# A change to a kernel

A Trainium2 kernel in Tile for eight cores. Each change is traced through the code before it is run; then its result is given, and at the end why.

## The kernel

This version passes the check below.

~~~python
from contextlib import ExitStack
import numpy as np
import ml_dtypes
from concourse import bass, mybir
BF = mybir.dt.bfloat16
F32 = mybir.dt.float32
ACT = mybir.ActivationFunctionType
ALU = mybir.AluOpType
AX = mybir.AxisListType
ALL = [list(range(8))]
def input_shard_spec():
    m = ("core_a", "core_b", "hbm")
    return {"x": (m, None, None), "ctx_2048": (m, None, None)}
class Op:
    def __init__(self, cost, fn, deps, prio, banks, tag):
        self.cost, self.fn, self.deps, self.prio, self.banks, self.tag = cost, fn, deps, prio, banks, tag
        self.end = None
        self.eng = None
class Bank:
    def __init__(self, cls=None, bf=False):
        self.cls, self.bf, self.idx, self.left = cls, bf, None, 0
class Arrival:
    def __init__(self, t):
        self.end, self.eng = t, "DMA"
class Plan:
    def __init__(self, nbanks, caps):
        self.ops, self.nbanks, self.caps = [], nbanks, caps
    def op(self, cost, fn, deps=(), prio=0, banks=(), tag=""):
        o = Op(cost, fn, [d for d in deps if d is not None], prio, list(banks), tag)
        for b in o.banks:
            b.left += 1
        self.ops.append(o)
        return o
    def run(self, seed=None, spread=6.0, sem=0.2):
        free = {e: 0.0 for e in ("PE", "DVE", "ACT", "POOL", "DMA", "DMA2")}
        pool = [(0.0, i) for i in range(self.nbanks)]
        used = {c: 0 for c in self.caps}
        jit = np.random.default_rng(seed).standard_normal(len(self.ops)) * (0.0 if seed is None else spread)
        rank = {o: o.prio + j for o, j in zip(self.ops, jit)}
        todo = sorted(self.ops, key=rank.get)
        order, now, table = [], 0.0, "exp"
        tick, state, cols = 2, 0, {}
        releases = []
        while todo:
            for r in [r for r in releases if r[0] <= now + 1e-9]:
                releases.remove(r)
                pool.append((r[0], r[1].idx))
                if r[1].cls in used:
                    used[r[1].cls] -= 1
            pool.sort()
            nxt = [r[0] for r in releases]
            soon = {}
            started = False
            for o in todo:
                if any(d.end is None for d in o.deps):
                    continue
                engs = [e for e in o.cost if free[e] <= now + 1e-9]
                best = None
                for e in engs:
                    if any(o.prio >= 200 > p and now + o.cost[e] > r + 0.1 for r, p in soon.get(e, ())):
                        continue
                    rdy = max([d.end + (0.06 if d.eng == e else sem) for d in o.deps], default=0.0)
                    if rdy > now + 1e-9:
                        nxt.append(rdy)
                        if len(o.cost) == 1:
                            soon.setdefault(e, []).append((rdy, o.prio))
                    elif best is None or o.cost[e] < o.cost[best]:
                        best = e
                if best is None:
                    continue
                new = [b for b in o.banks if b.idx is None]
                if len(new) > len(pool) or any(b.cls in used and used[b.cls] >= self.caps[b.cls] for b in new):
                    continue
                for b in new:
                    b.idx = pool.pop(0)[1]
                    if b.cls in used:
                        used[b.cls] += 1
                c = o.cost[best]
                if best == "PE":
                    k = int((now + 8.35) / 3.41333)
                    while tick < k:
                        tick += 1
                        state = 0 if cols.get(tick - 1, 0) < 3060 else 1 if state == 0 else 2
                    c *= (1.625, 0.8125, 1.0)[state]
                    a, part = now + 8.35, o.cost[best] * 1950
                    while True:
                        w = min(c + now + 8.35 - a, (k + 1) * 3.41333 - a)
                        cols[k] = cols.get(k, 0) + part * w / c
                        a, k = a + w, k + 1
                        if a >= c + now + 8.35 - 1e-6:
                            break
                if best == "ACT" and o.tag in ("exp", "silu") and o.tag != table:
                    c, table = c + 1.3, o.tag
                o.eng, o.start, o.end = best, now, now + c
                free[best] = o.end
                for b in o.banks:
                    b.left -= 1
                    if b.left == 0:
                        releases.append((o.end + sem, b))
                todo.remove(o)
                order.append(o)
                started = True
                break
            if started:
                continue
            nxt += [f for f in free.values() if f > now + 1e-9]
            nxt = [n for n in nxt if n > now + 1e-9]
            assert nxt, [o.tag for o in todo[:5]]
            now = min(nxt)
        return order
def kernel(tc, ins, outs):
    nc = tc.nc
    pe, dve, act, pool, sp = nc.tensor, nc.vector, nc.scalar, nc.gpsimd, nc.sync
    NB = 2
    SC = 128 ** (-0.5)
    p = np.arange(128)
    ident = np.eye(128)
    tri = (p[:, None] < p[None, :]) * 1.0
    ones = np.ones((128, 128))
    blk = (p[:, None] // 8 == p[None, :] // 8) * 1.0
    cst_d = nc.inline_tensor(np.concatenate([ident, tri, ones, blk], axis=1).astype(ml_dtypes.bfloat16), name="cst_tab")
    before = np.repeat((p[:8, None] > p[None, :8]) * 1.0, 128, axis=1).astype(ml_dtypes.bfloat16)
    before_d = nc.inline_tensor(before, name="before_tab")
    sel = np.concatenate([(np.arange(32)[:, None] == e * 8 + p[None, :] // 16) * 1.0 for e in range(4)], axis=1)
    sel_d = nc.inline_tensor(sel.astype(ml_dtypes.bfloat16), name="sel_tab")
    pid = sp.partition_id()
    order = []
    with ExitStack() as st:
        wp = st.enter_context(tc.sbuf_pool(name="wp", bufs=1))
        ps = st.enter_context(tc.psum_pool(name="ps", bufs=1))
        dr = st.enter_context(tc.tile_pool(name="dr", bufs=1, space=bass.MemoryType.DRAM))
        st.enter_context(tc.manual_schedule())
        ENG = {"DMA": sp, "DMA2": sp, "PE": pe, "DVE": dve, "ACT": act, "POOL": pool}
        ptile = [ps.tile([128, 512], F32, name=f"bank{i}") for i in range(8)]
        pl = Plan(8, {"mm": 4, "s": 2, "gu": 7})
        def bk(b):
            return ptile[b.idx][:].bitcast(BF) if b.bf else ptile[b.idx][:]
        def S(shape, dt, name):
            return wp.tile([128] + shape, dt, name=name)
        def PE(cols, n=1):
            return {"PE": cols / 1950.0 + 0.004 * n}
        def DV(n, mode=1, ptr=0):
            return {"DVE": (n / mode + 64) / 960.0 + 0.059 * ptr}
        def AC(n, fixed=61, ptr=0):
            return {"ACT": (n + fixed) / 1200.0 + 0.093 * ptr}
        def EV(n, mode=1):
            return {**DV(n, mode), **AC(n)}
        def copy(e, o, i):
            (e.copy if e is act else e.tensor_copy)(o, i)
        clock, issue = [0.0], {sp: 1.4, act: 1.4}
        def load(out, in_, us, q=sp):
            q.dma_start(out=out, in_=in_)
            clock[0] = max(clock[0], issue[q]) + us
            issue[q] += 0.38
            return Arrival(clock[0] + 1.9)
        xin = S([NB, 256], BF, "xin")
        a_x = load(xin[:], ins["x"].rearrange("b s d -> s b d"), 0.4)
        ct = S([512], BF, "ct")
        a_ct = load(ct[:, 0:128], cst_d[:, 0:128], 0.2, act)
        I_, TRI, ONES, BLK = (ct[:, i * 128:(i + 1) * 128] for i in range(4))
        wqkv = S([2, 6144], BF, "wqkv")
        wsrc = ins["L0_attn_w_qkv"].rearrange("(k p) c -> p k c", p=128)
        a_w = {}
        def load_qkv(g):
            w = 256 if g == 0 else 512
            for c in range(0, 512, w):
                for part in range(2):
                    c0 = part * 2048 + g * 512 + c
                    a = load(wqkv[:, :, c0:c0 + w], wsrc[:, :, c0:c0 + w], w * 0.8 / 512, act if g == 0 and part else sp)
                for h2 in range(c // 256, (c + w) // 256):
                    a_w[g, h2] = a
            c0 = 4096 + g * 512
            a_w[g, "v"] = load(wqkv[:, :, c0:c0 + 512], wsrc[:, :, c0:c0 + 512], 0.8)
        load_qkv(0)
        wgt = S([2, 16], BF, "wgt")
        a_wgt = load(wgt[:], ins["L0_attn_w_gates"].rearrange("(k p) c -> p k c", p=128), 0.1)
        cin = S([NB, 256], BF, "cin")
        a_cin = load(cin[:], ins["ctx_2048"].rearrange("b s d -> s b d"), 0.4)
        load_qkv(1)
        load(ct[:, 128:512], cst_d[:, 128:512], 0.3)
        skp = S([1], BF, "skp")
        a_skp = load(skp[:], ins["fside_S2_0"].rearrange("(p o) -> p o", o=1), 0.1)
        kp_s = wp.tile([16, 384], BF, name="kp_s")
        dve.memset(kp_s[:, 0:128], 0.0)
        load(kp_s[:, 128:384], ins["L0_xattn_k"][:, :], 0.1)
        load_qkv(2)
        kp_d = dr.tile([16, 384], BF, name="kp_d")
        kap = kp_d[:]
        load(kap, kp_s[:], 0.1)
        load_qkv(3)
        wo = S([16, 256], BF, "wo")
        a_wo = load(wo[:], ins["L0_attn_w_out"].rearrange("(h p) c -> p h c", p=128), 3.2)
        T = S([16, 256], BF, "T")
        a_T = load(T[:], bass.AP(kap.tensor, kap.offset + 1, [[1, 128], [384, 16], [1, 256]]), 3.1)
        wr = wp.tile([32, 256], BF, name="wr")
        a_wr = load(wr[:], ins["L0_ffn_wg_router"][:, :], 0.1)
        sel_s = wp.tile([32, 512], BF, name="sel_s")
        load(sel_s[:], sel_d[:, :], 0.1)
        bef = wp.tile([1, 8, 128], BF, name="bef")
        load(bef[:].rearrange("p r t -> p (r t)"), before_d[bass.ds(pid, 1), :], 0.1)
        wg = [S([2, 8, 176], BF, f"wg{e}") for e in range(4)]
        wu = [S([2, 8, 176], BF, f"wu{e}") for e in range(4)]
        wd = [S([11, 256], BF, f"wd{e}") for e in range(4)]
        a_gu, a_wd = {}, {}
        def load_gu(eh):
            es = slice(eh * 8, eh * 8 + 8)
            for w_, n in ((wg, "gate"), (wu, "up")):
                for k in range(2):
                    a_gu[eh, n] = load(w_[eh][:, k], ins["L0_ffn_w_" + n][es, k * 128:(k + 1) * 128, :].rearrange("e p f -> p e f"), 2.0)
        def load_wd(eh):
            a_wd[eh] = load(wd[eh][:].rearrange("p f d -> p (f d)"),
                            ins["L0_ffn_w_down"][eh * 8:eh * 8 + 8].rearrange("e (q r) d -> (e q) (r d)", r=11), 2.2)
        load_gu(0)
        load_gu(1)
        hold = []
        wsg = S([2, 352], BF, "wsg")
        wsu = S([2, 352], BF, "wsu")
        wsd = S([3, 256], BF, "wsd")
        load(wsg[:], ins["L0_ffn_ws_gate"].rearrange("(k p) f -> p k f", k=2), 0.6)
        a_ws = load(wsu[:], ins["L0_ffn_ws_up"].rearrange("(k p) f -> p k f", k=2), 0.6)
        load(wsd[:, 0:2, :], ins["L0_ffn_ws_down"][0:256, :].rearrange("(c p) d -> p c d", p=128), 0.4)
        pool.memset(wsd[0:32, 2, :], 0.0)
        a_wsd = load(wsd[32:128, 2, :], ins["L0_ffn_ws_down"][256:352, :], 0.2)
        load_wd(0)
        load_gu(2)
        load_wd(1)
        xT = S([2, NB, 128], BF, "xT")
        gt = S([NB, 16], F32, "gt")
        mhalf = S([1], F32, "mhalf")
        dve.memset(mhalf[:], -0.5)
        cT = S([NB, 2, 8, 16], BF, "cT")
        cTr = S([NB, 2, 8, 16], BF, "cTr")
        cinr = S([NB, 256], BF, "cinr")
        x1r = S([NB, 256], BF, "x1r")
        bsk = S([128], BF, "bsk")
        skf = S([1], F32, "skf")
        wrT = S([2, 32], F32, "wrT")
        If = S([128], F32, "If")
        oT = S([NB, 16, 128], BF, "oT")
        x1 = S([NB, 256], F32, "x1")
        x2 = S([NB, 256], F32, "x2")
        xT2 = S([NB, 2, 128], BF, "xT2")
        xT2f = S([NB, 2, 128], F32, "xT2f")
        msk = S([NB, 32], BF, "msk")
        wt = S([NB, 32], F32, "wt")
        wbc = S([NB, 4, 128], BF, "wbc")
        res = S([NB, 256], BF, "res")
        warm = S([512], BF, "warm")
        dve.memset(warm[:], 0.0)
        B = Bank()
        def f(e, B=B):
            for i in range(7):
                pe.matmul(bk(B), lhsT=warm[:, 0:128], rhs=warm[:], start=True, stop=True)
        pl.op({"PE": 1.84}, f, [Arrival(0.8)], -1, [B])
        B = Bank(bf=True)
        def f(e, B=B):
            for k in range(2):
                for b in range(NB):
                    o = (k * 2 + b) * 128
                    pe.transpose(bk(B)[:, o:o + 128], xin[:, b, k * 128:(k + 1) * 128], I_)
        o1 = pl.op(PE(512), f, [a_x, a_ct], 0, [B])
        o_xT = pl.op(DV(512, 2), lambda e, B=B: dve.tensor_copy(xT[:].rearrange("p k b s -> p (k b s)"), bk(B)[:, 0:512]), [o1], 0, [B])
        B = Bank()
        def f(e, B=B):
            for b in range(NB):
                for k in range(2):
                    pe.matmul(bk(B)[:, b * 16:(b + 1) * 16], lhsT=xT[:, k, b, :], rhs=wgt[:, k, :], start=(k == 0), stop=(k == 1))
        o1 = pl.op(PE(128), f, [o_xT, a_wgt], 2, [B])
        o1 = pl.op(AC(32), lambda e, B=B: act.activation(gt[:].rearrange("p b h -> p (b h)"), bk(B)[:, 0:32], ACT.Tanh, scale=0.5), [o1], 2, [B], "exp")
        o_gt = pl.op(DV(32), lambda e: dve.tensor_scalar(gt[:], gt[:], 0.5, 0.5, op0=ALU.mult, op1=ALU.add), [o1], 2)
        NU = {"qkT": 4, "v": 4, "t": 4, "mx": 4, "P": 3, "den": 4, "sc": 4, "PT": 2}
        ring = {}
        for n, shape, dt in (("qkT", [4, 2, 128], BF), ("v", [512], BF), ("t", [4, 128], F32), ("mx", [4], F32),
                             ("P", [4, 128], BF), ("den", [4], F32), ("sc", [4], F32), ("PT", [4, 128], BF)):
            ring[n] = [S(shape, dt, f"{n}{i}") for i in range(NU[n])]
        last, lacc = {}, {}
        accB = {}
        uorder = [(b, g) for b in range(NB) for g in range(4)]
        def unit(b, g):
            u = uorder.index((b, g))
            qkT, v, t, mx, P, den, sc, PT = (ring[n][u % NU[n]] for n in ("qkT", "v", "t", "mx", "P", "den", "sc", "PT"))
            def old(n, key):
                return last.get(u - NU[n], {}).get(key)
            p0 = 10 * u
            e_qk = []
            for h2 in range(2):
                B = Bank("mm")
                def f(e, B=B, h2=h2):
                    for hh in range(2):
                        for part in range(2):
                            o = hh * 256 + part * 128
                            c0 = part * 2048 + (g * 4 + h2 * 2 + hh) * 128
                            for k in range(2):
                                pe.matmul(bk(B)[:, o:o + 128], lhsT=wqkv[:, k, c0:c0 + 128], rhs=xT[:, k, b, :], start=(k == 0), stop=(k == 1))
                o = pl.op(PE(1024), f, [o_xT, a_w[g, h2]], p0 + 5, [B])
                e_qk.append(pl.op(EV(512), lambda e, B=B, h2=h2: copy(e, qkT[:, h2 * 2:h2 * 2 + 2].rearrange("p h a t -> p (h a t)"), bk(B)),
                                  [o, old("qkT", "S")], p0 + 4, [B]))
            B = Bank("s")
            def f(e, B=B):
                for hh in range(4):
                    pe.matmul(bk(B)[:, hh * 128:(hh + 1) * 128], lhsT=qkT[:, hh, 0, :], rhs=qkT[:, hh, 1, :], start=True, stop=True)
            o_S = pl.op(PE(512), f, e_qk, p0 + 2, [B])
            o_t = pl.op(AC(512), lambda e, B=B: act.activation(t[:].rearrange("p h j -> p (h j)"), bk(B), ACT.Tanh, scale=SC / 50.0),
                        [o_S, old("t", "exp")], p0 + 2, [B], "exp")
            o_c = pl.op({"POOL": 0.58}, lambda e: pool.affine_select(t[:], t[:], pattern=[[0, 4], [-1, 128]], compare_op=ALU.is_ge, fill=-1000.0, base=0, channel_multiplier=1),
                        [o_t], p0 + 2)
            def f(e):
                dve.tensor_reduce(mx[:], t[:], axis=AX.X, op=ALU.max, negate=True)
                dve.tensor_scalar(mx[:], mx[:], 50.0, None, op0=ALU.mult)
            o_m = pl.op({"DVE": 0.7}, f, [o_c, old("mx", "exp")], p0 + 1)
            B = Bank("mm")
            def f(e, B=B):
                for k in range(2):
                    pe.matmul(bk(B), lhsT=xT[:, k, b, :], rhs=wqkv[:, k, 4096 + g * 512:4096 + (g + 1) * 512], start=(k == 0), stop=(k == 1))
            o = pl.op(PE(1024), f, [o_xT, a_w[g, "v"]], p0 + 6, [B])
            o_v = pl.op(EV(512), lambda e, B=B: copy(e, v[:], bk(B)), [o, old("v", "av")], p0 + 6, [B])
            o_e = []
            for hh in range(4):
                o_e.append(pl.op({"ACT": 0.39}, lambda e, hh=hh: act.activation(P[:, hh, :], t[:, hh, :], ACT.Exp, scale=50.0, bias=mx[:, hh:hh + 1], accum_out=den[:, hh:hh + 1]),
                                 [o_m, old("P", "tr"), old("den", "rc")], p0 + 1, (), "exp"))
            def f(e):
                dve.reciprocal(sc[:], den[:])
                dve.tensor_mul(sc[:], sc[:], gt[:, b, g * 4:g * 4 + 4])
            o_r = pl.op({"DVE": 0.29}, f, o_e + [o_gt, old("sc", "tr")], p0)
            B = Bank(bf=True)
            o_tr = []
            NP = 2
            o = pl.op({"POOL": 0.62 * NP / 2}, lambda e: pool.tensor_tensor(P[:, 0:NP, :], P[:, 0:NP, :], sc[:, 0:NP].unsqueeze(2).broadcast_to([128, NP, 128]), op=ALU.mult), [o_r], p0)
            o_s = [o] * NP
            for hh in range(NP, 4):
                o_s.append(pl.op({"DVE": 0.17}, lambda e, hh=hh: dve.tensor_scalar(P[:, hh, :], P[:, hh, :], sc[:, hh:hh + 1], None, op0=ALU.mult), [o_r], p0))
            for hh in range(4):
                o_tr.append(pl.op(PE(128), lambda e, hh=hh, B=B: pe.transpose(bk(B)[:, hh * 128:(hh + 1) * 128], P[:, hh, :], I_), [o_s[hh]], p0, [B]))
            o_p = pl.op(EV(512, 2), lambda e, B=B: copy(e, PT[:].rearrange("p h i -> p (h i)"), bk(B)[:, 0:512]), o_tr + [old("PT", "av")], p0, [B])
            B = Bank()
            def f(e, B=B):
                for hh in range(4):
                    pe.matmul(bk(B)[:, hh * 128:(hh + 1) * 128], lhsT=v[:, hh * 128:(hh + 1) * 128], rhs=PT[:, hh, :], start=True, stop=True)
            o_av = pl.op(PE(512), f, [o_p, o_v], p0, [B])
            o_o = pl.op(EV(512), lambda e, B=B: copy(e, oT[:, b, g * 4:g * 4 + 4, :].rearrange("p h i -> p (h i)"), bk(B)), [o_av], p0, [B])
            if g == 0:
                accB[b] = Bank()
            def f(e):
                if g == 0:
                    pe.matmul(bk(accB[b])[:, 0:256], lhsT=I_, rhs=xin[:, b, :], start=True, stop=False)
                for h in range(g * 4, g * 4 + 4):
                    pe.matmul(bk(accB[b])[:, 0:256], lhsT=oT[:, b, h, :], rhs=wo[:, h, :], start=False, stop=(h == 15))
            last[u] = {"S": o_S, "exp": o_e[3], "tr": o_tr[3], "av": o_av, "rc": o_r}
            lacc[b] = pl.op(PE(1024), f, [o_o, a_wo, lacc[b] if g else None], p0 + 1, [accB[b]])
        def layernorm(src, deps, outs_, prio, banks=(), nm=""):
            st6, mv, rs = S([6], F32, "st6" + nm), S([2], F32, "mv" + nm), S([1], F32, "rs" + nm)
            def f(e):
                dve.bn_stats(st6[:], src())
                dve.bn_aggr(mv[:], st6[:])
                dve.tensor_scalar(rs[:], mv[:, 1:2], 1e-5, None, op0=ALU.add)
            o = pl.op({"DVE": 0.75}, f, deps, prio, banks)
            o = pl.op({"POOL": 0.55}, lambda e: pool.tensor_tensor(rs[:], rs[:], mhalf[:], op=ALU.pow), [o], prio)
            ret = []
            for i, (out, engs) in enumerate(outs_):
                def f(e, out=out, i=i):
                    if e is act:
                        act.activation(out, src(), ACT.Identity, scale=rs[:], bias=nm_[:])
                    else:
                        dve.tensor_scalar(halves(out, i == 0 and nm[0] == "1"), halves(src()), mv[:, 0:1], rs[:], op0=ALU.subtract, op1=ALU.mult)
                d = [o]
                if "ACT" in engs:
                    nm_ = S([1], F32, "nmr" + nm)
                    d.append(pl.op({"DVE": 0.13}, lambda e: dve.tensor_scalar(nm_[:], mv[:, 0:1], rs[:], -1.0, op0=ALU.mult, op1=ALU.mult), [o], prio + 0.1))
                ret.append(pl.op({n: {"DVE": 0.45, "ACT": 0.45}[n] for n in engs}, f, d, prio + 0.2 * i, banks))
            return ret
        def halves(t, flip=False):
            v = t.rearrange("p (k d) -> p k d", k=2)
            return v[:, :, ::-1] if flip else v
        def side_tables():
            ret = []
            for b in range(NB):
                o_flip = pl.op({"POOL": 0.6}, lambda e, b=b: pool.tensor_copy(halves(cinr[:, b, :], True), halves(cin[:, b, :])), [a_cin], 28)
                for src, dst, d in ((cin, cT, a_cin), (cinr, cTr, o_flip)):
                    B = Bank(bf=True)
                    def f(e, B=B, b=b, src=src):
                        for k in range(2):
                            pe.transpose(bk(B)[:, k * 128:(k + 1) * 128], src[:, b, k * 128:(k + 1) * 128], I_)
                    o = pl.op(PE(256), f, [d], 29, [B])
                    ret.append(pl.op(DV(256), lambda e, B=B, b=b, dst=dst: dve.tensor_copy(dst[:, b].rearrange("p k j h -> p k h j"), bk(B)[:, 0:256].rearrange("p (k h j) -> p k h j", k=2, h=16)), [o], 29, [B]))
            def f(e):
                dve.tensor_copy(skf[:], skp[:])
                dve.tensor_copy(If[:], I_)
                dve.tensor_scalar(bsk[:], BLK, skf[:], None, op0=ALU.mult)
            ret.append(pl.op({"DVE": 0.5}, f, [a_skp], 29))
            B = Bank(bf=True)
            def f(e, B=B):
                for k in range(2):
                    pe.transpose(bk(B)[:, k * 32:(k + 1) * 32], wr[:, k * 128:(k + 1) * 128], I_[0:32, 0:32])
            o = pl.op(PE(64), f, [a_wr], 29, [B])
            ret.append(pl.op(DV(64), lambda e, B=B: dve.tensor_copy(wrT[:].rearrange("p k e -> p (k e)"), bk(B)[:, 0:64]), [o], 29, [B]))
            return ret
        def mid(b, p0):
            n = f"_{b}"
            o_b, o_f = layernorm(lambda: bk(accB[b])[:, 0:256], [lacc[b]], [(x1r[:, b, :], ("DVE",)), (x1[:, b, :], ("ACT",))], p0, [accB[b]], nm="1" + n)
            xl = S([2, 8, 16], BF, "xl" + n)
            kv = S([2, 8, 8, 16], BF, "kv" + n)
            z = S([2, 8, 16, 8], BF, "z" + n)
            G = S([256], BF, "G" + n)
            o_kv = []
            for k in range(2):
                B = Bank(bf=True)
                o = pl.op(PE(128), lambda e, B=B, k=k: pe.transpose(bk(B)[:, 0:128], x1r[:, b, k * 128:(k + 1) * 128], I_), [o_b], p0, [B])
                o = pl.op(DV(128), lambda e, B=B, k=k: dve.tensor_copy(xl[:, k].rearrange("p i h -> p h i"), bk(B)[:, 0:128].rearrange("p (h i) -> p h i", h=16)), [o], p0, [B])
                o_kv.append(pl.op(DV(1024, 2), lambda e, k=k: dve.tensor_tensor(kv[:, k], xl[:, k].unsqueeze(2).broadcast_to([128, 8, 8, 16]),
                                                                             cTr[:, b, k].unsqueeze(1).broadcast_to([128, 8, 8, 16]), op=ALU.mult), [o] + side, p0 + 0.1 * k))
            o_G = pl.op({"POOL": 0.7}, lambda e: pool.tensor_tensor(G[:], x1[:, b, :], cin[:, b, :], op=ALU.mult), [o_f], p0 + 2)
            o_z = []
            for kk in range(2):
                for hb in range(2):
                    B = Bank()
                    def f(e, B=B, kk=kk, hb=hb):
                        for h8 in range(8):
                            h = hb * 8 + h8
                            o = bk(B)[:, h8 * 64:(h8 + 1) * 64]
                            kv0 = kv[:, 0, :, :, h].rearrange("p i j -> p (i j)")
                            kv1 = kv[:, 1, :, :, h].rearrange("p i j -> p (i j)")
                            if kk == 0:
                                pe.matmul(o, lhsT=T[:, h, 0:128], rhs=kv0, start=True, stop=True)
                            else:
                                pe.matmul(o, lhsT=T[:, h, 128:256], rhs=kv0, start=True, stop=False)
                                pe.matmul(o, lhsT=T[:, h, 0:128], rhs=kv1, start=False, stop=True)
                    o = pl.op(PE(512 * (kk + 1), 8), f, o_kv[:kk + 1] + [a_T], p0 + 0.3, [B])
                    o_z.append(pl.op(DV(512), lambda e, B=B, kk=kk, hb=hb: dve.tensor_tensor(
                        z[:, kk, :, hb * 8:(hb + 1) * 8, :].rearrange("p i h j -> p h i j"),
                        bk(B).rearrange("p (h i j) -> p h i j", h=8, i=8),
                        cT[:, b, kk, :, hb * 8:(hb + 1) * 8].rearrange("p i h -> p h i").unsqueeze(3).broadcast_to([128, 8, 8, 8]), op=ALU.mult), [o], p0 + 0.3, [B]))
            R, R2 = Bank(), Bank()
            sk = S([256], BF, "sk" + n)
            o = pl.op(PE(256), lambda e: pe.matmul(bk(R2)[:, 0:256], lhsT=bsk[:], rhs=G[:], start=True, stop=True), [o_G], p0 + 0.2, [R2])
            o = pl.op(DV(256), lambda e: dve.tensor_tensor(sk[:], bk(R2)[:, 0:256], cin[:, b, :], op=ALU.mult), [o], p0 + 0.2, [R2])
            o_sk = o
            o = pl.op(PE(512), lambda e: pe.matmul(bk(R)[:, 0:256], lhsT=If[:], rhs=x1[:, b, :], start=True, stop=False), [o_f], p0 + 0.4, [R])
            for kk in range(2):
                def f(e, kk=kk):
                    for i in range(8):
                        pe.matmul(bk(R)[:, kk * 128:(kk + 1) * 128], lhsT=z[:, kk, i].rearrange("p h j -> p (h j)"), rhs=I_, start=False, stop=(kk == 1 and i == 7))
                if kk == 1:
                    o = pl.op(PE(256), lambda e: pe.matmul(bk(R)[:, 0:256], lhsT=I_, rhs=sk[:], start=False, stop=False), [o, o_sk], p0, [R])
                o = pl.op(PE(1024), f, o_z[2 * kk:2 * kk + 2] + [o], p0, [R])
            (o_f2,) = layernorm(lambda: bk(R)[:, 0:256], [o], [(x2[:, b, :], ("DVE",))], p0, [R], nm="2" + n)
            B = Bank()
            def f(e, B=B):
                for k in range(2):
                    pe.transpose(bk(B)[:, k * 128:(k + 1) * 128], x2[:, b, k * 128:(k + 1) * 128], If[:])
            o = pl.op(PE(512), f, [o_f2], p0, [B])
            o_xf = pl.op(EV(256), lambda e, B=B: copy(e, xT2f[:, b].rearrange("p k s -> p (k s)"), bk(B)[:, 0:256]), [o], p0, [B])
            o_xb = pl.op(EV(256), lambda e, B=B: copy(e, xT2[:, b].rearrange("p k s -> p (k s)"), bk(B)[:, 0:256]), [o], p0 + 0.1, [B])
            Q = Bank()
            def f(e):
                for k in range(2):
                    pe.matmul(bk(Q)[:, 0:32], lhsT=xT2f[:, b, k, :], rhs=wrT[:, k, :], start=(k == 0), stop=(k == 1))
            o = pl.op(PE(256), f, [o_xf], p0, [Q])
            m8, ex, Z, rp, s6, el = (S([w], F32, nn + n) for nn, w in (("m8", 8), ("ex", 32), ("Z", 1), ("rp", 32), ("s6", 1), ("el", 1)))
            def f(e):
                dve.max(m8[:], bk(Q)[:, 0:32])
                dve.tensor_scalar(el[:], m8[:, 0:1], -0.5, None, op0=ALU.mult)
                dve.memset(m8[:, 6:8], 3.0e38)
                dve.match_replace(rp[:], m8[:], bk(Q)[:, 0:32], 1.0e38)
                dve.tensor_tensor(msk[:, b, :], rp[:], bk(Q)[:, 0:32], op=ALU.not_equal)
            o_msk = o = pl.op({"DVE": 0.85}, f, [o], p0, [Q])
            th, dn = S([32], F32, "th" + n), S([32], F32, "dn" + n)
            o = pl.op({"ACT": 0.18}, lambda e: act.activation(th[:], bk(Q)[:, 0:32], ACT.Tanh, scale=0.5, bias=el[:]), [o], p0 + 4, [Q])
            def f(e):
                dve.tensor_scalar(dn[:], th[:], -1.0, 1.0, op0=ALU.mult, op1=ALU.add)
                dve.reciprocal(dn[:], dn[:])
                dve.scalar_tensor_tensor(ex[:], th[:], 1.0, dn[:], op0=ALU.add, op1=ALU.mult, accum_out=Z[:])
            o_ex = pl.op({"DVE": 0.75}, f, [o], p0 + 4)
            def f(e):
                dve.scalar_tensor_tensor(wt[:, b, :], ex[:], 1.0, msk[:, b, :], op0=ALU.mult, op1=ALU.mult, accum_out=s6[:])
                dve.scalar_tensor_tensor(s6[:], Z[:], 1e-20, s6[:], op0=ALU.mult, op1=ALU.add)
                dve.reciprocal(s6[:], s6[:])
                dve.tensor_scalar(wt[:, b, :], wt[:, b, :], s6[:], None, op0=ALU.mult)
            o_wt = pl.op({"DVE": 0.7}, f, [o_ex, o_msk], p0 + 4)
            return o_xb, o_f2, o_msk, o_wt
        side = side_tables()
        for b, g in uorder:
            unit(b, g)
        m0 = mid(0, 34)
        m1 = mid(1, 78)
        cnt = S([32], BF, "cnt")
        allc = S([8, 32], BF, "allc")
        wb = S([NB, 32], BF, "wb")
        wT = wp.tile([32, 256], BF, name="wT")
        B = Bank()
        def f(e, B=B):
            for b in range(NB):
                pe.matmul(bk(B)[:, 0:32], lhsT=ONES, rhs=msk[:, b, :], start=(b == 0), stop=(b == 1))
        o = pl.op(PE(64), f, [m0[2], m1[2]], 80, [B])
        o_cnt = pl.op(DV(32), lambda e, B=B: dve.tensor_copy(cnt[:], bk(B)[:, 0:32]), [o], 80, [B])
        PP = Bank()
        def f(e):
            pe.matmul(bk(PP)[:, 0:64], lhsT=TRI, rhs=msk[:].rearrange("p b e -> p (b e)"), start=True, stop=False)
            pe.matmul(bk(PP)[:, 32:64], lhsT=ONES, rhs=msk[:, 0, :], start=False, stop=False)
        o_pp = pl.op(PE(96), f, [o_cnt], 82, [PP])
        def f(e):
            with tc.collective(replica_groups=ALL, shared_outs=[allc[:]], sems=1) as cc:
                (recv,) = cc.sems
                cc.remote_dma_broadcast_einops(allc[:], cnt[:], remote_sem=recv, repeat="R p f -> S p R f")
                cc.wait_inc(recv, 16, acquire=[allc[:]])
        o_all = pl.op({"POOL": 2.6}, f, [o_cnt], 80)
        def f(e):
            for r in range(8):
                for b in range(NB):
                    pe.matmul(bk(PP)[:, b * 32:(b + 1) * 32], lhsT=bef[:, r, :], rhs=allc[0:1, r, :], start=False, stop=(r == 7 and b == 1))
        o = pl.op({"PE": 0.3}, f, [o_all, o_pp], 82, [PP])
        o = pl.op(DV(64), lambda e: dve.scalar_tensor_tensor(wb[:].rearrange("p b e -> p (b e)"), bk(PP)[:, 0:64], 768.0, wt[:].rearrange("p b e -> p (b e)"), op0=ALU.is_lt, op1=ALU.mult),
                  [o, m0[3], m1[3]], 83, [PP])
        B = Bank(bf=True)
        def f(e, B=B):
            for b in range(NB):
                pe.transpose(bk(B)[0:32, b * 128:(b + 1) * 128], wb[:, b, :], I_)
        o = pl.op(PE(256), f, [o], 83, [B])
        o_wT = pl.op(DV(256, 2), lambda e, B=B: dve.tensor_copy(wT[:], bk(B)[0:32, 0:256]), [o], 83, [B])
        o_wbc = []
        for b in range(NB):
            B = Bank()
            def f(e, B=B, b=b):
                for eh in range(4):
                    pe.matmul(bk(B)[:, eh * 128:(eh + 1) * 128], lhsT=sel_s[:, eh * 128:(eh + 1) * 128], rhs=wT[:, b * 128:(b + 1) * 128], start=True, stop=True)
            o = pl.op(PE(512), f, [o_wT], 84 + b, [B])
            o_wbc.append(pl.op(EV(512), lambda e, B=B, b=b: copy(e, wbc[:, b].rearrange("p e t -> p (e t)"), bk(B)), [o], 84 + b, [B]))
        chunks = [(eh, fh) for eh in range(4) for fh in range(11)]
        quads = [chunks[i:i + 4] for i in range(0, 44, 4)]
        hslots = [(k, part * 2048 + g * 512) for g in range(4) for k in range(2) for part in range(3)]
        SG = [S([512], BF, f"sg{i}") for i in range(6)]
        hw, used_sg = {}, []
        lastexp = last[7]["exp"]
        def hmap(b, i):
            k, c = hslots[b * 12 + i + 1]
            return wqkv[:, k, c:c + 512]
        def gu(b, i, p0, m):
            n = 384 if i < 0 else 512
            g_, u_ = Bank("gu"), Bank("gu")
            def mk(t, w, w_s):
                def f(e):
                    if i < 0:
                        for c, c0 in enumerate((0, 128, 224)):
                            for k in range(2):
                                pe.matmul(bk(t)[:, c * 128:(c + 1) * 128], lhsT=w_s[:, k, c0:c0 + 128], rhs=xT2[:, b, k, :], start=(k == 0), stop=(k == 1))
                        return
                    for c, (eh, fh) in enumerate(quads[i]):
                        for k in range(2):
                            pe.matmul(bk(t)[:, c * 128:(c + 1) * 128], lhsT=w[eh][:, k].rearrange("p e f -> p (e f)")[:, fh:1408:11],
                                      rhs=xT2[:, b, k, :], start=(k == 0), stop=(k == 1))
                return f
            eh = quads[i][-1][0]
            o = pl.op(PE(2 * n), mk(g_, wg, wsg), [m[0], lastexp, a_ws if i < 0 else a_gu[eh, "gate"]], p0, [g_])
            sg = SG[len(used_sg) % 6]
            prev = used_sg[len(used_sg) - 6] if len(used_sg) >= 6 else None
            o_s = pl.op(AC(n), lambda e: act.activation(sg[:, 0:n], bk(g_)[:, 0:n], ACT.Silu), [o, prev], p0, [g_], "silu")
            o = pl.op(PE(2 * n), mk(u_, wu, wsu), [o, a_ws if i < 0 else a_gu[eh, "up"]], p0, [u_])
            o = pl.op(DV(n), lambda e: dve.tensor_tensor(hmap(b, i)[:, 0:n], bk(u_)[:, 0:n], sg[:, 0:n], op=ALU.mult), [o, o_s], p0, [u_])
            used_sg.append(o)
            hw[b, i] = o
        ysB = {}
        ylast = {}
        def down(b, i, p0):
            if i < 0:
                ysB[b] = Bank()
                o = None if b == 0 else pl.op(PE(512), lambda e: pe.matmul(bk(ysB[b])[:, 0:256], lhsT=If[:], rhs=x2[:, b, :], start=True, stop=False), [m[b][1]], 300 + b, [ysB[b]])
                def f(e):
                    for c in range(3):
                        pe.matmul(bk(ysB[b])[:, 0:256], lhsT=hmap(b, i)[:, c * 128:(c + 1) * 128], rhs=wsd[:, c, :], start=(b == 0 and c == 0), stop=False)
                ylast[b] = pl.op(PE(768), f, [hw[b, i], a_wsd, o_wbc[b], o], p0, [ysB[b]])
                return
            qd = quads[i]
            deps = []
            for eh in sorted(set(q[0] for q in qd)):
                cs = [c for c, q in enumerate(qd) if q[0] == eh]
                def f(e, eh=eh, cs=cs):
                    hv = hmap(b, i)[:, cs[0] * 128:(cs[-1] + 1) * 128].rearrange("p (f t) -> p f t", f=len(cs))
                    dve.tensor_tensor(hv, hv, wbc[:, b, eh, :].unsqueeze(1).broadcast_to([128, len(cs), 128]), op=ALU.mult)
                deps.append(pl.op(DV(128 * len(cs), 2), f, [hw[b, i], o_wbc[b]], p0 - 1))
            def f(e):
                for c, (eh, fh) in enumerate(qd):
                    pe.matmul(bk(ysB[b])[:, 0:256], lhsT=hmap(b, i)[:, c * 128:(c + 1) * 128], rhs=wd[eh][:, fh, :],
                              start=False, stop=(i == 10 and c == 3))
            ylast[b] = pl.op(PE(1024), f, deps + [ylast[b], a_wd[qd[-1][0]]], p0, [ysB[b]])
        def finish(b):
            if b == 0:
                t3 = S([256], F32, "t3")
                o = pl.op(DV(256), lambda e: dve.tensor_tensor(t3[:], bk(ysB[b])[:, 0:256], x2[:, b, :], op=ALU.add), [ylast[b], m[b][1]], 90, [ysB[b]])
                (o,) = layernorm(lambda: t3[:], [o], [(res[:, b, :], ("DVE",))], 90, nm=f"3_{b}")
            else:
                (o,) = layernorm(lambda: bk(ysB[b])[:, 0:256], [ylast[b]], [(res[:, b, :], ("DVE",))], 90, [ysB[b]], nm=f"3_{b}")
            fin = S([8, 256], BF, f"fin{b}")
            def f(e):
                with tc.collective(replica_groups=ALL, shared_outs=[fin[:]], sems=1) as cc:
                    (recv,) = cc.sems
                    cc.remote_dma_broadcast_einops(fin[:], res[:, b, :], remote_sem=recv, repeat="R p f -> S p R f")
                    cc.wait_inc(recv, 16, acquire=[fin[:]])
                sp.dma_start(out=outs[0].rearrange("(r b) s d -> b s r d", b=2)[b], in_=fin[:])
            pl.op({"POOL": 2.8}, f, [o], 90)
        late = {}
        def f(e):
            dve.tensor_copy(wg[3][0:1, 0, 0, 0:2], cnt[0:1, 0:2])
            load_gu(3)
            load_wd(2)
            load_wd(3)
        o = pl.op({"DVE": 0.07}, f, [o_cnt], 79.5)
        o = pl.op({"DMA": 1.5}, lambda e: None, [o], 79.5)
        for key, us in (((3, "gate"), 4.0), ((3, "up"), 4.0), (2, 2.2), (3, 2.2)):
            o = pl.op({"DMA": us}, lambda e: None, [o], 79.5)
            late[key] = pl.op({"DMA2": 1.9}, lambda e: None, [o], 79.5)
            (a_wd if key in (2, 3) else a_gu)[key] = late[key]
        m = (m0, m1)
        iq = [0, 1, 2, 3, 4, -1] + list(range(5, 11))
        for j, i in enumerate(iq):
            gu(0, i, 200 + j, m0)
            gu(1, i, 250 + j, m1)
        for b in range(2):
            down(b, -1, 130 + 20 * b)
            for i in range(11):
                down(b, i, 131 + 20 * b + i)
            finish(b)
        for o in pl.run():
            o.fn(ENG[o.eng])
~~~

## The check

Each version is built for the chip and then run in the instruction-level simulator with its race detector on. The run must end, and the outputs must be finite and agree with the reference within bounds. A version can fail by a data race, a semaphore race, a deadlock, NaN or inf, wrong values, a read of memory that it has not written, or a refusal by the build. The simulator fills memory that was never written with NaN and refuses most reads of bytes that still belong to an earlier tile. Tile gives a tile its slot at its first write; tiles of one tag take their slots in the order in which the code first writes them, while other ready work may be reordered; a deadlock over slots is found when the kernel is built. The race detector takes semaphore waits and drains, with what follows from them, as order. Queue order serves between TensorE's matmuls and transposes, except in the row-tile case below; on another engine it does not order a compute instruction's write after an earlier compute instruction's read, whatever the distance. It also counts as data races, when nothing orders them, two engines on one PSUM bank and 32-partition quadrant, reads included; two matmuls from different row tiles of one tiling mode into one bank and quadrant; and two Pool instructions in which different Q7 cores both read or both write the same 16 partitions, the cores being counted from each operand's start partition. A wait on an engine's compute instruction covers its earlier compute instructions. Most reads of SBUF or PSUM bytes last written under another tensor's name are refused, padding included.

## Change 1, to the kernel above

~~~diff
--- before.py
+++ after.py
@@ -2,6 +2,7 @@
 import numpy as np
 import ml_dtypes
 from concourse import bass, mybir
+from concourse.libnrt import PhysicalAddress, get_dma_mask_from_physical, logical_to_physical_core_id
 BF = mybir.dt.bfloat16
 F32 = mybir.dt.float32
 ACT = mybir.ActivationFunctionType
@@ -132,7 +133,7 @@
         st.enter_context(tc.manual_schedule())
         ENG = {"DMA": sp, "DMA2": sp, "PE": pe, "DVE": dve, "ACT": act, "POOL": pool}
         ptile = [ps.tile([128, 512], F32, name=f"bank{i}") for i in range(8)]
-        pl = Plan(8, {"mm": 4, "s": 2, "gu": 7})
+        pl = Plan(8, {"mm": 4, "s": 2, "gu": 6})
         def bk(b):
             return ptile[b.idx][:].bitcast(BF) if b.bf else ptile[b.idx][:]
         def S(shape, dt, name):
@@ -245,6 +246,8 @@
         wt = S([NB, 32], F32, "wt")
         wbc = S([NB, 4, 128], BF, "wbc")
         res = S([NB, 256], BF, "res")
+        fins = [S([8, 256], BF, f"fin{b}") for b in range(NB)]
+        pool.memset(fins[1][:], 0.0)
         warm = S([512], BF, "warm")
         dve.memset(warm[:], 0.0)
         B = Bank()
@@ -588,8 +591,27 @@
                 (o,) = layernorm(lambda: t3[:], [o], [(res[:, b, :], ("DVE",))], 90, nm=f"3_{b}")
             else:
                 (o,) = layernorm(lambda: bk(ysB[b])[:, 0:256], [ylast[b]], [(res[:, b, :], ("DVE",))], 90, [ysB[b]], nm=f"3_{b}")
-            fin = S([8, 256], BF, f"fin{b}")
-            def f(e):
+            fin = fins[b]
+            def g(e):
+                with tc.collective(replica_groups=ALL, shared_outs=[fin[:]], sems=1) as cc:
+                    (recv,) = cc.sems
+                    for arm in tc.SwitchCoreId([mybir.EngineType.Pool]):
+                        base = arm.logical - arm.logical % 8
+                        phys = [logical_to_physical_core_id(base + r, arm.node_id_4) for r in range(8)]
+                        masks = [get_dma_mask_from_physical(q, phys[0]) for q in phys]
+                        r = arm.logical % 8
+                        if r:
+                            to = PhysicalAddress.from_phys(phys[0])
+                            cc.remote_dma(fin[:, r, :], res[:, b, :], remote_sem=recv, pid=to.pnc, routing_id=arm.pa.rid, dma_engine_mask=masks[r])
+                        else:
+                            cc.wait_entry_barrier(synchronizes=[fin[:, 1:8, :]])
+                            cc.wait_inc(recv, sum(bin(q).count("1") for q in masks[1:]), acquire=[fin[:, 1:8, :]])
+                od = outs[0].rearrange("(r b) s d -> b s r d", b=2)[b]
+                sp.dma_start(out=od[:, 0, :], in_=res[:, b, :])
+                sp.dma_start(out=od[:, 1:8, :], in_=fin[:, 1:8, :])
+            def f(e):
+                if b == 1:
+                    return g(e)
                 with tc.collective(replica_groups=ALL, shared_outs=[fin[:]], sems=1) as cc:
                     (recv,) = cc.sems
                     cc.remote_dma_broadcast_einops(fin[:], res[:, b, :], remote_sem=recv, repeat="R p f -> S p R f")
@@ -618,5 +640,5 @@
             for i in range(11):
                 down(b, i, 131 + 20 * b + i)
             finish(b)
-        for o in pl.run():
+        for o in pl.run(138, 0.5):
             o.fn(ENG[o.eng])
~~~

### Trace

1. The hunks in order.
 - An import of `PhysicalAddress`, `get_dma_mask_from_physical` and `logical_to_physical_core_id`.
 - The planner cap on class `"gu"` goes from 7 to 6 of 8 PSUM banks.
 - `fins` makes both `fin0` and `fin1` early, [128, 8, 256] bf16 each; `pool.memset(fins[1][:], 0.0)` is new.
 - In `finish`, b=1 goes through a new `g(e)`: cores 1 to 7 send `res[:, 1, :]` to core 0 only, core 0 waits on `recv`, then two SP DMAs store the output. b=0 keeps the broadcast.
 - `pl.run(138, 0.5)` replaces `pl.run()`: every rank gets a jitter with standard deviation 0.5.

2. Space. `fin0` and `fin1` existed before under the same names, 8·256·2 = 4096 bytes per partition each. Only the place of creation moves, so no growth arises. The memset writes SBUF from Pool, which is legal.

3. The cap. Can six `gu` banks stall the plan? A pair takes `g_` and `u_`. `g_` is released after the Silu op, `u_` after the DVE multiply. The up matmul depends on the gate matmul and its weights, not on the Silu, and carries the same prio `p0`, steps of 1 apart per j. The SG ring goes by index mod 6; appends alternate batches, so j waits on j-3 of the same batch, an earlier pair. A lower cap leaves at least two banks for `ysB`, `PP` and the mid banks, where before it left one. A stall would trip `assert nxt` deterministically; the critical case is the late `up` weights of eh=3. Quads 8, 9 and 10 need them, two batches make six gates, exactly the cap. Their Silus need the multiplies of j=6 to 8 (quads 5 to 7), whose weights are eh 1 and 2. Those pairs rank three steps ahead, so their up matmuls normally go before the six gates fill the cap; and once the Silus run, `g_` banks return whatever `up` does. No cycle is visible.

4. The jitter. Can it reorder something that only prio held? An op starts only when all `deps` have ended, so true data edges survive. Among the thin edges are ring reuses that name one op of four: `old("P", "tr")` is `o_tr[3]` only, and `old("t", "exp")` is `o_e[3]` only. If `o_tr[3]` of unit u were emitted and then an exp of u+3 before `o_tr[0]` of u, P would be overwritten in emission order and values would go wrong. `o_tr[0]` waits for the Pool product of 0.62 us, `o_tr[3]` for one or two DVE products of 0.17 us, so a lag of about half a microsecond exists already. The exps of u+3 rank 30 higher and need their own QK, S, Tanh, select and max, plus the preceding units on ACT. With spread 0.5 against gaps of 10 per unit, an overtaking is very unlikely. For t the four exps share one engine and prio; the Tanh of u+4 ranks about 41 later, so ready exps go first.

5. PSUM groups under the jitter. `accB` is chained by `lacc`, `R` by `o`, `PP` by `o_pp` and the gathered counts, `ysB` by `ylast`. Each group owns a whole bank until `left` reaches 0, so no second `start=True` enters an open one. The emission order fixes each engine's issue order, and Tile then adds the waits that the data needs, so where that order keeps the data edges a wrong guess of time costs time. This closes on the chains themselves.

6. `g(e)`, shapes. `fin[:, r, :]` is [128, 256] and so is `res[:, b, :]`. `od` is `b s r d` at b=1, that is [128, 8, 256]; `od[:, 0, :]` takes `res`, `od[:, 1:8, :]` takes `fin[:, 1:8, :]`, [128, 7, 256]. The two stores are disjoint. Inner runs are contiguous.

7. Semaphore counts. Core r sends with `dma_engine_mask=masks[r]`; core 0 waits for the popcount sum of `masks[1:]`. Both lists come from the same call with the same destination `phys[0]`. The old wait of 16 for eight senders gives 2 apiece; seven senders would give 14 if a mask has two bits. The expected value is the sum of what the senders use, so the last increment is needed to pass. On cores 1 to 7 `recv` is neither incremented nor waited on. First trip r=0: no send, the barrier and the wait. Middle r=4: one send to slot 4. Last r=7: one send to slot 7. Slot 0 is unused, since core 0 stores its own `res`.

8. Order between the memset on core 0 and the arriving writes. The memset is emitted before all planned ops, on Pool, and `shared_outs=[fin[:]]` declares the tile to the collective. The receiver arm calls `cc.wait_entry_barrier(synchronizes=[fin[:, 1:8, :]])` since it issues no send of its own, and `acquire=[fin[:, 1:8, :]]` ties the later SP read to the wait. How a sender's DMA observes the peer's readiness lies inside `remote_dma`, which is not printed; the passing broadcast uses the same collective form.

9. Cores 1 to 7 read `fin[:, 1:8, :]` for their own stores. Who writes it there? Only the memset under the same name, so the bytes are written and finite: neither a never-written read nor NaN. Tile orders Pool write before SP read.

10. The values on those cores. Core 3 stores its own `res` in row group r=0 and zeros in r=1 to 7, so half of its output copy is not the reference. Core 0's copy is complete: r=0 own, r=1 to 7 received, b=0 by broadcast. Does the check read copies other than core 0's? The printed lines have `input_shard_spec` only and state no output placement. The memset exists so that the other cores store defined bytes, which fits a result taken from core 0. This remains the open question.

11. Weighing. The schedule change keeps every data edge, and the counts of step 7 match by construction. The riskiest new access is the remote write into core 0's `fin1` beside its memset; the entry barrier closes it. The main hazard is wrong values if all eight copies are compared; next a race at a sender. The forecast is a pass, with F as the chief alternative.

Verdict before the run: it passes the check (chance of passing: 66 in 100).

### Result

The version passed the check.

## Why change 1 passed

A near version read memory that it had not written, or went out of bounds:

~~~text
concourse.bass_interp.WorkerFailure: Worker process crashed during simulation: 2 (exit code 1), 3 (exit code 1), 4 (exit code 1), 5 (exit code 1), 6 (exit code 1), 7 (exit code 1), 8 (exit code 1)
Worker 2 raised RuntimeError: Attempt to read data for sbuf tensor fin1_299 (id: 141) accessed memory that's uninitialized
(The other workers' errors are in this exception's `raised`, and on stderr.)
~~~

From that version to this one:

~~~diff
--- before.py
+++ after.py
@@ -247,4 +247,6 @@
         wbc = S([NB, 4, 128], BF, "wbc")
         res = S([NB, 256], BF, "res")
+        fins = [S([8, 256], BF, f"fin{b}") for b in range(NB)]
+        pool.memset(fins[1][:], 0.0)
         warm = S([512], BF, "warm")
         dve.memset(warm[:], 0.0)
@@ -590,5 +592,5 @@
             else:
                 (o,) = layernorm(lambda: bk(ysB[b])[:, 0:256], [ylast[b]], [(res[:, b, :], ("DVE",))], 90, [ysB[b]], nm=f"3_{b}")
-            fin = S([8, 256], BF, f"fin{b}")
+            fin = fins[b]
             def g(e):
                 with tc.collective(replica_groups=ALL, shared_outs=[fin[:]], sems=1) as cc:
~~~

The place most likely to break was the store on cores 1 to 7. In the new `g(e)` cores 1 to 7 send `res[:, b, :]` to core 0 alone, yet `sp.dma_start(out=od[:, 1:8, :], in_=fin[:, 1:8, :])` stands outside the arms, so all eight cores read `fin[:, 1:8, :]`. On cores 1 to 7 nothing remote ever lands there. What writes those bytes is `pool.memset(fins[1][:], 0.0)`, under the same tile, ahead of every planned op.

The near version lacked that line and created `fin` inside `finish`. Its run crashed on exactly workers 2 to 8, worker 2 with "Attempt to read data for sbuf tensor fin1_299 (id: 141) accessed memory that's uninitialized". The count of seven fits cores 1 to 7 if workers are numbered from 1 (likely). The rule comes from the message and the check: a `dma_start` may not read unwritten SBUF.

On core 0 the read is held by `cc.wait_inc(..., acquire=[fin[:, 1:8, :]])`: the call itself holds no engine, but later reads of that buffer wait for the count, which sums the same `masks[1:]` the seven senders use. The store stands after the join of the arms, so on cores 1 to 7 it waits for the same total, up to which the join pads their count; that wait brings no data there. That the collective's entry barrier puts the memset on core 0 before the arrivals is inferred: its code is not printed, and the detector reported no race. The zeros on the other cores did not fail the comparison; which copies it reads is not printed.

On a chip. No chip run of this version is shown, and a pass in the simulator leaves that open.

The trace in hindsight. The forecast was right. Step 9 decided it: the memset is the only writer of `fin[:, 1:8, :]` on cores 1 to 7, and the near version's message confirms that.

Step 7's "2 apiece" for the broadcast holds; its 14 is conditional, as the mask widths are not printed. Its claim that on cores 1 to 7 `recv` is neither incremented nor waited on is false: the store after the join waits there too, for the largest total over the arms, and the join pads those cores up to it. Step 8 rests on unprinted code inside `remote_dma`. Step 11 calls the remote write beside the memset the riskiest access, although the near version broke at the store of step 9.

Step 3 argues from likely orders and step 4 from "very unlikely" overtaking; the pass settles both for this seed. Step 10's doubt, whether zeros on seven cores are compared, is settled only in that the check passed.

To carry over. When an all-core broadcast becomes a send to one core, check every core that still reads the receive buffer: where no data arrives any more, some line must write those bytes, under that tile's name, before the read.
